# A change to a kernel

A Trainium2 kernel in raw Bass. Each change is traced through the code before it is run; then its result is given, and at the end why.

## The inputs

From the reference program:

~~~python
kernel_name = 'mk_sandwich_d2_jaxref_r8_1e5724'
~~~

The reference program's inputs, by name, type and shape:

~~~text
L0_attn_x: float32 [4, 1024, 256]
L0_attn_W: float32 [256, 768]
L0_attn_b: float32 [768]
L0_ffn_gate_W_packed: int32 [2048, 128]
L0_ffn_gate_scales: float32 [2048, 8]
L0_ffn_up_W_packed: int32 [2048, 128]
L0_ffn_up_scales: float32 [2048, 8]
L0_ffn_down_W_packed: int32 [256, 1024]
L0_ffn_down_scales: float32 [256, 64]
L1_attn_Wq: float32 [256, 256]
L1_attn_Wk: float32 [256, 256]
L1_attn_Wv: float32 [256, 256]
L1_attn_Wu: float32 [256, 256]
L1_attn_Wo: float32 [256, 256]
L1_ffn_gate_w: float32 [8, 256]
L1_ffn_gate_b: float32 [8]
L1_ffn_bias: float32 [8]
L1_ffn_w1: float32 [8, 176, 256]
L1_ffn_b1: float32 [8, 176]
L1_ffn_w2: float32 [8, 256, 176]
L1_ffn_b2: float32 [8, 256]
~~~

## The kernel

This version passes the check below. Parts that the changes do not touch are left out, as marked.

~~~python
from contextlib import ExitStack
import concourse.bass as bass
from concourse import mybir
ALU = mybir.AluOpType
ACT = mybir.ActivationFunctionType
AX_X = mybir.AxisListType.X
F32 = mybir.dt.float32
F32R = mybir.dt.float32r
I32 = mybir.dt.int32
U32 = mybir.dt.uint32
FP8 = mybir.dt.float8e4
P = 128
D = 256
KC = D // P
B = 4
TOK = 4 * 1024
NT = TOK // P
GT = 4
GW = GT * P
NG = NT // GT
ST = NT // B
MLP = 2048
FC = MLP // P
E, EH = 8, 176
MH = E * EH
MC = MH // P
HD = 16
NH = D // HD
EPS = 1e-5
CREDIT = 1
NEWTON = 3
E_BASE = 2.718281828459045
FP8_UNIT = 64.0
FRONT0 = {"A": 0, "B": NG, "C": 2 * NG, "D": 3 * NG}
UPDATE0 = {"B": 0, "C": 2 * NG, "D": 3 * NG}
G0, U0, G1, U1, O0, O1, T0, T1 = range(8)
DQ = FC
LEAD = {"B": 5, "D": 9}
def in_attention_update(g):
    return 0 if isinstance(g, int) and g == 0 else g * 2 - 1
# ... lines 41 to 44 left out
def build_program(nc, x_in, wqkv, bqkv, packed, scales, wl1, wo, w1, b1, w2, b2, gate_w, gate_b, gate_bias,
                  ident_in, mask_in, sel_in, out):
    with ExitStack() as ctx:
        def place(name, shape, dt, at):
            at = (at + 31) // 32 * 32
            size = 4
            for n in shape[1:]:
                size *= n
            assert at + size <= nc.sbuf_usable_end, (name, at + size)
            return nc.alloc_sbuf_tensor_at(name, shape, dt, offset=at), at + size
        top = nc.sbuf_base
        x, top = place("x", [P, NT, D], F32, top)
        xn, top = place("xn", [P, GT, D], F32, top)
        xh0, top = place("xh0", [P, KC, GW], F32R, top)
        xh1, top = place("xh1", [P, KC, GW], F32R, top)
        xl0, top = place("xl0", [P, KC, GW], F32R, top)
        xl1, top = place("xl1", [P, KC, GW], F32R, top)
        xh, xl = (xh0, xh1), (xl0, xl1)
        ident, top = place("ident", [P, P], F32, top)
        fstats, top = place("fstats", [P, GT, 6], F32, top)
        fmv, top = place("fmv", [P, GT, 2], F32, top)
        fvar, top = place("fvar", [P, GT], F32, top)
        frstd, top = place("frstd", [P, GT], F32, top)
        ustats, top = place("ustats", [P, GT, 6], F32, top)
        umv, top = place("umv", [P, GT, 2], F32, top)
        uvar, top = place("uvar", [P, GT], F32, top)
        urstd, top = place("urstd", [P, GT], F32, top)
        unm, top = place("unm", [P, GT], F32, top)
        neghalf, top = place("neghalf", [P, 64], F32, top)
        colsum, top = place("colsum", [P, NG, 6], F32, top)
        coltot, top = place("coltot", [P, B, 6], F32, top)
        colrn, top = place("colrn", [P, B, 4], F32, top)
        colkv, top = place("colkv", [P, B, 2], F32, top)
        colc, top = place("colc", [P, NG, 2], F32, top)
        bq, top = place("bq", [P, 6], F32, top)
        b1s, region_q = place("b1s", [P, MC], F32, top)
        qT, region_w = place("qT", [P, KC, TOK], F32, region_q)
        wch, at = place("wch", [P, KC, 4 * D], F32R, region_q)
        wcl, at = place("wcl", [P, KC, 4 * D], F32R, at)
        woh, at = place("woh", [P, KC, D], F32R, at)
        wol, at = place("wol", [P, KC, D], F32R, at)
        wcraw, at = place("wcraw", [P, KC, 5 * D], F32, region_w - KC * 5 * D * 4)
        assert at <= region_w
        sel, at = place("sel", [2 * E, MH], F32, region_q)
        selr, at = place("selr", [2 * E, MH], F32R, at)
        assert at <= region_q + 2 * KC * 4 * D * 4
        gw, at = place("gw", [P, KC, E], F32, region_w - KC * 5 * D * 4)
        gwh, at = place("gwh", [P, KC, E], F32R, at)
        gwl, at = place("gwl", [P, KC, E], F32R, at)
        gb, at = place("gb", [P, 2, E], F32, at)
        gbs, at = place("gbs", [P, E], F32, at)
        b2s, at = place("b2s", [2 * E, D], F32, at)
        b2h, at = place("b2h", [2 * E, D], F32R, at)
        b2l, at = place("b2l", [2 * E, D], F32R, at)
        score, at = place("score", [P, GT, E], F32, at)
        best, at = place("best", [P, GT, 8], F32, at)
        besti, at = place("besti", [P, GT, 8], U32, at)
        bestf, at = place("bestf", [P, GT, 8], F32, at)
        iota, at = place("iota", [P, E], F32, at)
        gap, at = place("gap", [P, GT], F32, at)
        ebase, at = place("ebase", [P, GT], F32, at)
        second, at = place("second", [P, GT], F32, at)
        denom, at = place("denom", [P, GT], F32, at)
        gate1, at = place("gate1", [P, GT], F32, at)
        gate2, at = place("gate2", [P, GT], F32, at)
        pick1, at = place("pick1", [P, GT, E], F32, at)
        pick2, at = place("pick2", [P, GT, E], F32, at)
        comb, at = place("comb", [P, GT, 2 * E], F32R, at)
        combT0, at = place("combT0", [2 * E, GW], F32R, at)
        combT1, at = place("combT1", [2 * E, GW], F32R, at)
        combT = (combT0, combT1)
        assert at <= region_w
        wah, at = place("wah", [P, KC, 3 * D], F32R, region_w)
        wal, region_f = place("wal", [P, KC, 3 * D], F32R, at)
        hid0, at = place("hid0", [P, GW], F32, region_w)
        hid1, at = place("hid1", [P, GW], F32, at)
        hh0, at = place("hh0", [P, GW], F32R, at)
        hh1, at = place("hh1", [P, GW], F32R, at)
        hl0, at = place("hl0", [P, GW], F32R, at)
        hl1, at = place("hl1", [P, GW], F32R, at)
        assert at <= region_f
        hid, hh, hl = (hid0, hid1), (hh0, hh1), (hl0, hl1)
        wfh, at = place("wfh", [P, DQ, 3, 2, P], F32R, region_f)
        wfl, region_s = place("wfl", [P, DQ, 3, 2, P], F32R, at)
        waraw, _ = place("waraw", [P, KC, 3 * D], F32, region_s - KC * 3 * D * 4)
        qh, at = place("qh", [P, KC, ST * P], F32R, region_f)
        ql, at = place("ql", [P, KC, ST * P], F32R, at)
        kvh0, at = place("kvh0", [P, 2 * D], F32R, at)
        kvh1, at = place("kvh1", [P, 2 * D], F32R, at)
        kvl0, at = place("kvl0", [P, 2 * D], F32R, at)
        kvl1, at = place("kvl1", [P, 2 * D], F32R, at)
        kvh, kvl = (kvh0, kvh1), (kvl0, kvl1)
        us, at = place("us", [P, NT, D], F32, at)
        obuf, at = place("obuf", [P, ST, D], F32, at)
        sq, at = place("sq", [P, GT, D], F32, at)
        oh, at = place("oh", [P, KC, GW], F32R, at)
        ol, at = place("ol", [P, KC, GW], F32R, at)
        state, at = place("state", [P, KC, P], F32, at)
        stateh, at = place("stateh", [P, KC, P], F32R, at)
        statel, at = place("statel", [P, KC, P], F32R, at)
        mask, at = place("mask", [P, P], F32, at)
        hsum, at = place("hsum", [P, ST * NH], F32, at)
        hrstd, at = place("hrstd", [P, ST * NH], F32, at)
        hwork, at = place("hwork", [P, ST * NH], F32, at)
        w1raw_at = region_s - KC * MH * 4
        assert at <= w1raw_at
        w1raw, _ = place("w1raw", [P, KC, MH], F32, w1raw_at)
        w2raw, _ = place("w2raw", [P, MC, D], F32, region_w)
        w1h, at = place("w1h", [P, KC, MH], F32R, region_f)
        w1l, at = place("w1l", [P, KC, MH], F32R, at)
        w2h, at = place("w2h", [P, MC, D], F32R, at)
        w2l, at = place("w2l", [P, MC, D], F32R, at)
        assert at <= w1raw_at
        pk, at = place("pk", [P, 3, P], I32, region_s)
        sc, at = place("sc", [P, 3, P], F32, at)
        code, at = place("code", [P, 3, P], I32, at)
        field, at = place("field", [P, 3, P], I32, at)
        ksb, at = place("ksb", [P, GW], F32, at)
        weight, at = place("weight", [P, 3, 2, P], F32, at)
        rT, at = place("rT", [P, KC, GW], F32, region_s)
        ry, at = place("ry", [P, GT, D], F32, at)
        ps = ctx.enter_context(nc.psum_tensor("ps", [P, 8, GW], F32))
        def token_major(bank):
            return ps[:, bank:bank + 2, :].rearrange("p b (t c) -> p (b t) c", t=2)
        tok_banks = token_major(T0)
        names = ("w1_hi w1_lo w2_hi w2_lo sel_hi rt_hi rt_lo sel_raw u_neg "
                 "waited consts x_even x_odd wa_raw pk_in sc_in wc_raw wd_raw out_stored "
                 "half_ready wa_hi wa_lo "
                 "f_stats f_mv f_var f_rstd f_xn f_turned f_hi f_lo "
                 "u_turned u_stats u_mv u_var u_rstd u_nm u_normed u_added u_scaled "
                 "proj k_copied k_done v_done q_done "
                 "dq_f dq_code dq_scale dq_w dq_hi dq_lo "
                 "col_tot col_rn col_c0 col_c "
                 "pre_ready up_ready act_done hid_ready hid_hi hid_lo down_done "
                 "acc_copied "
# ... lines 180 to 183 left out
                 ).split()
        S = {n: ctx.enter_context(nc.semaphore(n)) for n in names}
        x_loaded = (S["x_even"], S["x_odd"])
        block = ctx.enter_context(nc.Block())
        def apart(eng):
            eng.sem_inc(S["waited"], 1)
        def sequences(eng, first, last, body):
            with eng.Fori(first, last + 1) as b:
                body(b)
# ... lines 193 to 209 left out
            body(B - 1, last_b=True)
        @block.sync
        def _(sp):
            sp.dma_start(ident[:], ident_in).then_inc(S["consts"], 16)
            sp.dma_start(bq[:], bqkv).then_inc(S["consts"], 16)
            sp.dma_start(b1s[:], b1).then_inc(S["consts"], 16)
            sp.dma_start(x[:, 0:GT, :], x_in[0:GT].rearrange("t p c -> p t c")).then_inc(S["x_even"], 16)
            sp.dma_start(waraw[:], wqkv).then_inc(S["wa_raw"], 16)
            sp.dma_start(x[:, GT:2 * GT, :], x_in[GT:2 * GT].rearrange("t p c -> p t c")).then_inc(S["x_odd"], 16)
            def phase_a(b, last_b=False):
                for half in range(2):
                    g = b * 2 + half
                    if not last_b:
                        sp.wait_ge(x_loaded[half], b * 16 + 16)
                        sp.dma_start(x[:, bass.ds(g * GT + 2 * GT, GT), :],
                                     x_in[bass.ds(g * GT + 2 * GT, GT)].rearrange("t p c -> p t c")) \
                            .then_inc(x_loaded[half], 16)
                    for s in range(2):
                        step = g * 2 + s
                        sp.wait_ge(S["dq_code"], CREDIT + step)
                        sp.dma_start(pk[:], packed[bass.ds(step, 1)].rearrange("o p (m c) -> (o p) m c", m=3)) \
                            .then_inc(S["pk_in"], 16)
                        sp.wait_ge(S["dq_w"], CREDIT + step)
                        rows = scales[bass.ds(step * 8, 8)].unsqueeze(1).to_broadcast([8, 16, 3 * P])
                        sp.dma_start(sc[:].rearrange("p m c -> p (m c)"), rows).then_inc(S["sc_in"], 16)
            sequences(sp, 0, B - 2, phase_a)
            phase_a(B - 1, last_b=True)
            sp.wait_ge(S["u_scaled"], NG)
# ... lines 238 to 260 left out
        def _(pe):
            def product(dst, terms, start=True, stop=True, group_check=True):
                n = len(terms)
                for k, (ah, al, bh, bl) in enumerate(terms):
                    pe.matmul(dst, ah, bl, start=start and k == 0, stop=False, skip_group_check=not group_check)
                    pe.matmul(dst, ah, bh, start=False, stop=False, skip_group_check=not group_check)
                    last = pe.matmul(dst, al, bh, start=False, stop=stop and k == n - 1,
                                     skip_group_check=not group_check)
                return last
            def front(F, updates):
                if not (isinstance(updates, int) and updates == 0):
                    pe.wait_ge(S["u_normed"], updates)
                if not (isinstance(F, int) and F == 0):
                    pe.wait_ge(S["f_lo"], F * 2)
                pe.wait_ge(S["f_xn"], F + 1)
                for k in range(KC):
                    for t in range(GT):
                        last = pe.transpose(ps[:, T0 + k, t * P:(t + 1) * P], xn[:, t, k * P:(k + 1) * P], ident[:])
                last.then_inc(S["f_turned"], 1)
            def update_turn(updates, fronts):
                if not (isinstance(updates, int) and updates == 0):
                    pe.wait_ge(S["u_normed"], updates)
                pe.wait_ge(S["f_lo"], fronts * 2)
                for t in range(GT):
                    for k in range(KC):
                        last = pe.transpose(tok_banks[:, t, k * P:(k + 1) * P], rT[:, k, t * P:(t + 1) * P], ident[:])
                last.then_inc(S["u_turned"], 1)
            def front_ready(F):
                pe.wait_ge(S["f_hi"], F * 2 + 2)
                pe.wait_ge(S["f_lo"], F * 2 + 2)
            pe.wait_ge(S["consts"], 48)
            front(0, 0)
            pe.wait_ge(S["wa_hi"], 1)
            pe.wait_ge(S["wa_lo"], 1)
            def phase_a(b, last_b=False):
                for half in range(2):
# ... lines 297 to 300 left out
                    for n, (m, bank, reader) in enumerate(order):
# ... lines 302 to 307 left out
                        cols = slice(m * P, (m + 1) * P)
                        product(ps[:, bank, :], [(wah[:, k, cols], wal[:, k, cols], xh[half][:, k, :], xl[half][:, k, :])
                                                 for k in range(KC)]).then_inc(S["proj"], 1)
                        if n == 3 and not (last_b and half == 1):
                            front(g + 1, 0)
            sequences(pe, 0, B - 2, phase_a)
            phase_a(B - 1, last_b=True)
# ... lines 315 to 349 left out
                    last = product(ps[:, O0 + m, :], [(wfh[:, step, 2, c % 2, :], wfl[:, step, 2, c % 2, :],
                                                       hh[slot][:], hl[slot][:])], start=c == 0, stop=c == FC - 1)
                return last
            def attention_turn(g):
                pe.wait_ge(S["u_scaled"], g + 1)
                update_turn(in_attention_update(g), g + FRONT0["B"])
            def mlp_slot(g, half, c, left, prev):
                if c == 1 and prev is not None:
                    result_turn("B", prev)
                if c == 5 and left > 0:
                    attention_turn(g + 1)
                if c == 10:
                    front(g + (FRONT0["B"] + 1), g * 2 + 2 if left > 0 else 2 * NG - 1)
            attention_turn(0)
            front(FRONT0["B"], 1)
            front_ready(FRONT0["B"])
            pe.wait_ge(S["dq_hi"], DQ)
            pe.wait_ge(S["dq_lo"], CREDIT + DQ)
            run_groups(pe, LEAD["B"], FC, *hidden_layer("B", FC, mlp_pre, mlp_down, mlp_slot))
# ... lines 369 to 529 left out
            run_groups(pe, LEAD["D"], MC, *hidden_layer("D", MC, expert_pre, expert_down, expert_slot))
            result_turn("D", NG - 1, True)
        @block.scalar
        def _(act):
            def front(F, half):
                act.wait_ge(S["f_turned"], F + 1)
                for k in range(KC):
                    act.activation(xh[half][:, k, :], ps[:, T0 + k, :], ACT.Copy).then_inc(S["f_hi"], 1)
            def update(n, bank=T0):
                act.wait_ge(S["u_rstd"], n + 1)
                act.wait_ge(S["u_nm"], n + 1)
                act.wait_ge(S["u_added"], n)
                for t in range(GT):
                    last = act.activation(ry[:, t, :], token_major(bank)[:, t, :], ACT.Identity,
                                          bias=unm[:, t:t + 1], scale=urstd[:, t:t + 1])
                last.then_inc(S["u_normed"], 1)
            act.sem_inc(S["k_done"], CREDIT)
# ... lines 547 to 552 left out
            def phase_a(b, last_b=False):
                for half in range(2):
# ... lines 555 to 569 left out
                            dequant_hi(0)
                    if not (last_b and half == 1):
                        front(g + 1, 1 - half)
                    for m in range(KC):
                        act.wait_ge(S["proj"], g * 6 + (5 + m))
                        act.activation(qT[:, m, bass.ds(g * GW, GW)], ps[:, 4 + m, :], ACT.Identity,
                                       bias=bq[:, m:m + 1])
# ... lines 577 to 580 left out
            sequences(act, 0, B - 2, phase_a)
            phase_a(B - 1, last_b=True)
            def copy_acc(g, phase, n):
                act.wait_ge(S["down_done"], g * FC + FC if phase == "B" else g * MC + (NG * FC + MC))
                act.wait_ge(S["u_turned"], n)
                for m in range(KC):
                    act.activation(rT[:, m, :], ps[:, O0 + m, :], ACT.Copy).then_inc(S["acc_copied"], 1)
            def hidden_layer(phase, chunks, func, bias, slot_work):
                n0 = 0 if phase == "B" else NG * FC
                def chunk(g, half, c, left):
                    n = g * chunks + (c + n0)
                    par = (half * chunks + c) % 2
                    act.wait_ge(S["pre_ready"], n + 1)
                    act.activation(hid[par][:], ps[:, par * 2, :], func, bias=bias(c)).then_inc(S["act_done"], 1)
                    act.wait_ge(S["hid_ready"], n + 1)
                    if not (isinstance(n, int) and n < 2):
                        act.wait_ge(S["down_done"], n - 1)
                    act.activation(hh[par][:], hid[par][:], ACT.Copy).then_inc(S["hid_hi"], 1)
                return (lambda: None), chunk, slot_work
            def mlp_slot(g, half, c, left, prev):
                if c == 0 and prev is not None:
                    copy_acc(prev, "B", prev * 2 + 2)
                if c == 4 and prev is not None:
                    update(prev * 2 + 2)
                if c == 8 and left > 0:
                    update(in_attention_update(g + 1))
                if c == 12:
                    front(g + (FRONT0["B"] + 1), 1 - half)
                if c == 14 and left == 0:
                    act.wait_ge(S["wc_raw"], 32)
                    act.activation(wch[:], wcraw[:, :, 0:4 * D], ACT.Copy).then_inc(S["wc_hi"], 1)
                    act.activation(woh[:], wcraw[:, :, 4 * D:5 * D], ACT.Copy).then_inc(S["wc_hi"], 1)
            update(0)
            front(FRONT0["B"], 0)
            act.preload_act_table(ACT.Gelu_apprx_tanh)
            run_groups(act, LEAD["B"], FC, *hidden_layer("B", FC, ACT.Gelu_apprx_tanh, lambda c: 0.0, mlp_slot))
            copy_acc(NG - 1, "B", 2 * NG - 1)
            act.preload_act_table(ACT.Silu)
            def kv_u(g, t):
# ... lines 620 to 703 left out
            act.wait_ge(S["sel_raw"], 16)
            act.activation(selr[:], sel[:], ACT.Copy).then_inc(S["sel_hi"], 1)
            update(NG - 1 + UPDATE0["C"])
            run_groups(act, LEAD["D"], MC, *hidden_layer("D", MC, ACT.Silu, lambda c: b1s[:, c:c + 1], expert_slot))
            copy_acc(NG - 1, "D", NG - 1 + UPDATE0["D"])
            update(NG - 1 + UPDATE0["D"])
        @block.vector
        def _(dve):
            dve.memset(neghalf[:], -0.5).then_inc(S["half_ready"], 1)
            dve.sem_inc(S["dq_code"], CREDIT)
            dve.sem_inc(S["v_done"], CREDIT)
            dve.sem_inc(S["o_lo"], CREDIT)
            def front_stats(F, g, updates):
                dve.wait_ge(S["u_added"], updates)
                apart(dve)
                for t in range(GT):
                    last = dve.bn_stats(fstats[:, t, :], x[:, bass.ds(g * GT + t, 1), :].rearrange("p o c -> p (o c)"))
                last.then_inc(S["f_stats"], 1)
                dve.wait_ge(S["f_stats"], F + 1)
                apart(dve)
                for t in range(GT):
                    last = dve.bn_aggr(fmv[:, t, :], fstats[:, t, :])
                last.then_inc(S["f_mv"], 1)
            def front_norm(F, g):
                dve.wait_ge(S["f_rstd"], F + 1)
                dve.wait_ge(S["f_turned"], F)
                for t in range(GT):
                    last = dve.tensor_scalar(xn[:, t, :], x[:, bass.ds(g * GT + t, 1), :].rearrange("p o c -> p (o c)"),
                                             fmv[:, t, 0:1], frstd[:, t:t + 1], ALU.subtract, ALU.mult)
                last.then_inc(S["f_xn"], 1)
            def front_lo(F, half):
                for k in range(KC):
                    dve.wait_ge(S["f_hi"], F * 2 + (k + 1))
                    dve.tensor_tensor(xl[half][:, k, :], ps[:, T0 + k, :], xh[half][:, k, :].bitcast(F32),
                                      ALU.subtract).then_inc(S["f_lo"], 1)
            def update_stats(n, bank=T0):
                dve.wait_ge(S["u_turned"], n + 1)
                apart(dve)
                for t in range(GT):
                    last = dve.bn_stats(ustats[:, t, :], token_major(bank)[:, t, :])
                last.then_inc(S["u_stats"], 1)
                dve.wait_ge(S["u_stats"], n + 1)
                if not (isinstance(n, int) and n == 0):
                    dve.wait_ge(S["u_nm"], n)
                apart(dve)
                for t in range(GT):
                    last = dve.bn_aggr(umv[:, t, :], ustats[:, t, :])
                last.then_inc(S["u_mv"], 1)
            dve.wait_ge(S["x_even"], 16)
            front_stats(0, 0, 0)
            front_norm(0, 0)
            dve.wait_ge(S["wa_hi"], 1)
# ... lines 756 to 758 left out
            def phase_a(b, last_b=False):
                for half in range(2):
                    g = b * 2 + half
                    def codes(s):
                        step = g * 2 + s
                        f0 = step * 6
                        dve.wait_ge(S["sc_in"], step * 16 + 16)
                        dve.tensor_scalar(sc[:], sc[:], FP8_UNIT, None, ALU.mult).then_inc(S["dq_scale"], 1)
                        dve.wait_ge(S["pk_in"], step * 16 + 16)
                        dve.wait_ge(S["dq_w"], CREDIT + step)
                        dve.tensor_scalar(code[:], pk[:], 0x07, 2, ALU.bitwise_and, ALU.logical_shift_left) \
                            .then_inc(S["dq_f"], 1)
                        for n, (bitmask, shift) in enumerate(((0x08, 4), (0x70, 6), (0x80, 8))):
                            dve.wait_ge(S["dq_f"], f0 + (2 * n + 1))
                            dve.tensor_scalar(field[:], pk[:], bitmask, shift, ALU.bitwise_and,
                                              ALU.logical_shift_left).then_inc(S["dq_f"], 1)
                            dve.wait_ge(S["dq_f"], f0 + (2 * n + 2))
                            dve.tensor_tensor(code[:], code[:], field[:], ALU.bitwise_or) \
                                .then_inc(S["dq_f" if n < 2 else "dq_code"], 1)
                    front_next = not (last_b and half == 1)
                    if front_next:
                        gn = g + 1
# ... lines 781 to 794 left out
                    v_sum(1)
                    if front_next:
                        front_lo(gn, 1 - half)
                    codes(1)
            sequences(dve, 0, B - 2, phase_a)
            phase_a(B - 1, last_b=True)
            dve.wait_ge(S["k_done"], CREDIT + 2 * NG)
            dve.wait_ge(S["q_done"], CREDIT + 2 * NG)
            dve.wait_ge(S["v_done"], CREDIT + 2 * NG)
            sums = colsum[:].rearrange("p (b h) s -> p b h s", h=2)
            dve.tensor_tensor(coltot[:], sums[:, :, 0, :], sums[:, :, 1, :], ALU.add).then_inc(S["col_tot"], 1)
            dve.wait_ge(S["col_tot"], 1)
            dve.wait_ge(S["col_rn"], 1)
            dve.tensor_tensor(colkv[:], coltot[:, :, 4:6], colrn[:, :, 0:2], ALU.mult).then_inc(S["col_c0"], 1)
            dve.wait_ge(S["col_c0"], 1)
            factor = colc[:].rearrange("p (b h) c -> p b h c", h=2)
            for half in range(2):
                dve.tensor_tensor(factor[:, :, half, :], colkv[:], colrn[:, :, 2:4], ALU.mult).then_inc(S["col_c"], 1)
            dve.wait_ge(S["col_c"], 2)
            def scale(g, n):
                dve.wait_ge(S["u_turned"], n)
                for m in range(KC):
                    last = dve.tensor_scalar(rT[:, m, :], qT[:, m, bass.ds(g * GW, GW)],
                                             colc[:, bass.ds(g, 1), m], None, ALU.mult)
                last.then_inc(S["u_scaled"], 1)
            def hidden_layer(phase, chunks, slot_work):
                n0 = 0 if phase == "B" else NG * FC
                def chunk(g, half, c, left):
                    n = g * chunks + (c + n0)
                    par = (half * chunks + c) % 2
                    dve.wait_ge(S["act_done"], n + 1)
                    dve.wait_ge(S["up_ready"], n + 1)
                    dve.tensor_tensor(hid[par][:], hid[par][:], ps[:, par * 2 + 1, :], ALU.mult) \
                        .then_inc(S["hid_ready"], 1)
                    dve.wait_ge(S["hid_hi"], n + 1)
                    dve.tensor_tensor(hl[par][:], hid[par][:], hh[par][:].bitcast(F32), ALU.subtract) \
                        .then_inc(S["hid_lo"], 1)
                return (lambda: None), chunk, slot_work
            def mlp_slot(g, half, c, left, prev):
                if c == 3 and prev is not None:
                    update_stats(prev * 2 + 2)
                if left > 0:
                    n = g * 2 + 1
# ... lines 838 to 857 left out
                        .then_inc(S["wc_lo"], 1)
                    dve.tensor_tensor(wol[:], wcraw[:, :, 4 * D:5 * D], woh[:].bitcast(F32), ALU.subtract) \
                        .then_inc(S["wc_lo"], 1)
            scale(0, 0)
            update_stats(0)
            front_stats(FRONT0["B"], 0, 1)
            front_norm(FRONT0["B"], 0)
            front_lo(FRONT0["B"], 0)
# ... lines 866 to 919 left out
            def step(g, half, seq=None, h=None):
                first = isinstance(g, int) and g == 0
                F = g + (FRONT0["C"] + 1)
# ... lines 923 to 961 left out
            RC = 9
# ... lines 963 to 1048 left out
        def _(pool):
# ... lines 1050 to 1052 left out
            def front(F):
                pool.wait_ge(S["f_mv"], F + 1)
                pool.wait_ge(S["f_xn"], F)
                apart(pool)
                pool.tensor_scalar(fvar[:], fmv[:, :, 1], EPS, None, ALU.add).then_inc(S["f_var"], 1)
                pool.wait_ge(S["f_var"], F + 1)
                pool.tensor_tensor(frstd[:], fvar[:], neghalf[:, 0:GT], ALU.pow).then_inc(S["f_rstd"], 1)
            def update(n, g):
                pool.wait_ge(S["u_mv"], n + 1)
                apart(pool)
                pool.tensor_scalar(uvar[:], umv[:, :, 1], EPS, None, ALU.add).then_inc(S["u_var"], 1)
                pool.tensor_scalar(unm[:], umv[:, :, 0], -1.0, None, ALU.mult).then_inc(S["u_neg"], 1)
                pool.wait_ge(S["u_var"], n + 1)
                pool.tensor_tensor(urstd[:], uvar[:], neghalf[:, 0:GT], ALU.pow).then_inc(S["u_rstd"], 1)
                pool.wait_ge(S["u_neg"], n + 1)
                pool.wait_ge(S["u_rstd"], n + 1)
                pool.tensor_tensor(unm[:], unm[:], urstd[:], ALU.mult).then_inc(S["u_nm"], 1)
                pool.wait_ge(S["u_normed"], n + 1)
                apart(pool)
                xg = x[:, bass.ds(g * GT, GT), :]
                pool.tensor_tensor(xg, xg, ry[:], ALU.add).then_inc(S["u_added"], 1)
            front(0)
            def phase_a(b, last_b=False):
                for half in range(2):
                    g = b * 2 + half
                    if not (last_b and half == 1):
                        front(g + 1)
                    for s in range(2):
                        step = g * 2 + s
                        pool.wait_ge(S["dq_code"], CREDIT + step + 1)
                        pool.wait_ge(S["dq_scale"], step + 1)
                        pool.wait_ge(S["dq_lo"], CREDIT + step)
                        apart(pool)
                        low = code[:].bitcast(FP8).rearrange("p m (c e) -> p m e c", e=4)
                        for nib in range(2):
                            last = pool.tensor_tensor(weight[:, :, nib, :], low[:, :, nib, :], sc[:], ALU.mult)
                        last.then_inc(S["dq_w"], 1)
                        pool.wait_ge(S["dq_hi"], step + 1)
                        pool.tensor_tensor(wfl[:, bass.ds(step, 1)].rearrange("p o m n c -> p (o m n c)"),
                                           weight[:].rearrange("p m n c -> p (m n c)"),
                                           wfh[:, bass.ds(step, 1)].bitcast(F32).rearrange("p o m n c -> p (o m n c)"),
                                           ALU.subtract).then_inc(S["dq_lo"], 1)
            sequences(pool, 0, B - 2, phase_a)
            phase_a(B - 1, last_b=True)
            pool.wait_ge(S["col_tot"], 1)
            pool.tensor_tensor(colrn[:], coltot[:, :, 0:4], neghalf[:, 0:4 * B].rearrange("p (b s) -> p b s", b=B),
                               ALU.pow).then_inc(S["col_rn"], 1)
            update(0, 0)
            front(FRONT0["B"])
            def phase_b(b, last_b=False):
                for half in range(2):
                    g = b * 2 + half
                    last_g = last_b and half == 1
# ... lines 1106 to 1155 left out
def kernel(L0_attn_x, L0_attn_W, L0_attn_b, L0_ffn_gate_W_packed, L0_ffn_gate_scales, L0_ffn_up_W_packed,
# ... lines 1157 to 1172 left out
    arrays = {
# ... lines 1174 to 1189 left out
        "sel_in": np.tile(np.repeat(np.eye(E), EH, axis=1), (2, 1)).astype(np.float32),
# ... lines 1191 to 1193 left out
    args = [nc.dram_tensor(n, v.shape, mybir.dt.from_np(v.dtype), kind="ExternalInput").ap() for n, v in arrays.items()]
    out = nc.dram_tensor("out", (NT, P, D), F32, kind="ExternalOutput").ap()
# ... lines 1196 to 1200 left out
~~~

## The check

Each version is built for the chip and then run in the instruction-level simulator with its race detector on. The run must end, and the outputs must be finite and agree with the reference within bounds. A version can fail by a data race, a semaphore race, a deadlock, NaN or inf, wrong values, a read of memory that it has not written, or a refusal by the build. The simulator fills memory that was never written with NaN and refuses most reads of bytes that still belong to an earlier tile. The race detector takes semaphore waits and drains, with what follows from them, as order. Queue order serves between TensorE's matmuls and transposes, except in the row-tile case below; on another engine it does not order a compute instruction's write after an earlier compute instruction's read, whatever the distance. It also counts as data races, when nothing orders them, two engines on one PSUM bank and 32-partition quadrant, reads included; two matmuls from different row tiles of one tiling mode into one bank and quadrant; and two Pool instructions in which different Q7 cores both read or both write the same 16 partitions, the cores being counted from each operand's start partition. A wait on an engine's compute instruction covers its earlier compute instructions. Most reads of SBUF or PSUM bytes last written under another tensor's name are refused, padding included.

## Change 1, to the kernel above

~~~diff
--- before.py
+++ after.py
@@ -60,6 +60,8 @@
         xl0, top = place("xl0", [P, KC, GW], F32R, top)
         xl1, top = place("xl1", [P, KC, GW], F32R, top)
         xh, xl = (xh0, xh1), (xl0, xl1)
+        rT_first, _ = place("rT_first", [P, KC, GW], F32, top - 2 * KC * GW * 4)
+        ry_first, _ = place("ry_first", [P, GT, D], F32, top - 4 * KC * GW * 4)
         ident, top = place("ident", [P, P], F32, top)
         fstats, top = place("fstats", [P, GT, 6], F32, top)
         fmv, top = place("fmv", [P, GT, 2], F32, top)
@@ -155,8 +157,11 @@
         w2h, at = place("w2h", [P, MC, D], F32R, at)
         w2l, at = place("w2l", [P, MC, D], F32R, at)
         assert at <= w1raw_at
-        pk, at = place("pk", [P, 3, P], I32, region_s)
-        sc, at = place("sc", [P, 3, P], F32, at)
+        pk0, at = place("pk0", [P, 3, P], I32, region_s)
+        pk1, at = place("pk1", [P, 3, P], I32, at)
+        sc0, at = place("sc0", [P, 3, P], F32, at)
+        sc1, at = place("sc1", [P, 3, P], F32, at)
+        pk, sc = (pk0, pk1), (sc0, sc1)
         code, at = place("code", [P, 3, P], I32, at)
         field, at = place("field", [P, 3, P], I32, at)
         ksb, at = place("ksb", [P, GW], F32, at)
@@ -168,12 +173,12 @@
             return ps[:, bank:bank + 2, :].rearrange("p b (t c) -> p (b t) c", t=2)
         tok_banks = token_major(T0)
         names = ("w1_hi w1_lo w2_hi w2_lo sel_hi rt_hi rt_lo sel_raw u_neg "
-                 "waited consts x_even x_odd wa_raw pk_in sc_in wc_raw wd_raw out_stored "
+                 "waited consts x_even x_odd wa_raw pk_even pk_odd sc_even sc_odd wc_raw wd_raw out_stored "
                  "half_ready wa_hi wa_lo "
                  "f_stats f_mv f_var f_rstd f_xn f_turned f_hi f_lo "
                  "u_turned u_stats u_mv u_var u_rstd u_nm u_normed u_added u_scaled "
                  "proj k_copied k_done v_done q_done "
-                 "dq_f dq_code dq_scale dq_w dq_hi dq_lo "
+                 "dq_f dq_code dq_w dq_hi dq_lo "
                  "col_tot col_rn col_c0 col_c "
                  "pre_ready up_ready act_done hid_ready hid_hi hid_lo down_done "
                  "acc_copied "
@@ -184,6 +189,8 @@
                  ).split()
         S = {n: ctx.enter_context(nc.semaphore(n)) for n in names}
         x_loaded = (S["x_even"], S["x_odd"])
+        pk_loaded = (S["pk_even"], S["pk_odd"])
+        sc_loaded = (S["sc_even"], S["sc_odd"])
         block = ctx.enter_context(nc.Block())
         def apart(eng):
             eng.sem_inc(S["waited"], 1)
@@ -210,12 +217,19 @@
             body(B - 1, last_b=True)
         @block.sync
         def _(sp):
+            def load_step(step, s):
+                sp.dma_start(pk[s][:], packed[bass.ds(step, 1)].rearrange("o p (m c) -> (o p) m c", m=3)) \
+                    .then_inc(pk_loaded[s], 16)
+                rows = scales[bass.ds(step * 8, 8)].unsqueeze(1).to_broadcast([8, 16, 3 * P])
+                sp.dma_start(sc[s][:].rearrange("p m c -> p (m c)"), rows).then_inc(sc_loaded[s], 16)
+            sp.dma_start(x[:, 0:GT, :], x_in[0:GT].rearrange("t p c -> p t c")).then_inc(S["x_even"], 16)
+            sp.dma_start(waraw[:], wqkv).then_inc(S["wa_raw"], 16)
             sp.dma_start(ident[:], ident_in).then_inc(S["consts"], 16)
             sp.dma_start(bq[:], bqkv).then_inc(S["consts"], 16)
             sp.dma_start(b1s[:], b1).then_inc(S["consts"], 16)
-            sp.dma_start(x[:, 0:GT, :], x_in[0:GT].rearrange("t p c -> p t c")).then_inc(S["x_even"], 16)
-            sp.dma_start(waraw[:], wqkv).then_inc(S["wa_raw"], 16)
             sp.dma_start(x[:, GT:2 * GT, :], x_in[GT:2 * GT].rearrange("t p c -> p t c")).then_inc(S["x_odd"], 16)
+            for s in range(2):
+                load_step(s, s)
             def phase_a(b, last_b=False):
                 for half in range(2):
                     g = b * 2 + half
@@ -224,14 +238,12 @@
                         sp.dma_start(x[:, bass.ds(g * GT + 2 * GT, GT), :],
                                      x_in[bass.ds(g * GT + 2 * GT, GT)].rearrange("t p c -> p t c")) \
                             .then_inc(x_loaded[half], 16)
-                    for s in range(2):
-                        step = g * 2 + s
-                        sp.wait_ge(S["dq_code"], CREDIT + step)
-                        sp.dma_start(pk[:], packed[bass.ds(step, 1)].rearrange("o p (m c) -> (o p) m c", m=3)) \
-                            .then_inc(S["pk_in"], 16)
-                        sp.wait_ge(S["dq_w"], CREDIT + step)
-                        rows = scales[bass.ds(step * 8, 8)].unsqueeze(1).to_broadcast([8, 16, 3 * P])
-                        sp.dma_start(sc[:].rearrange("p m c -> p (m c)"), rows).then_inc(S["sc_in"], 16)
+                    if not (last_b and half == 1):
+                        for s in range(2):
+                            step = g * 2 + s
+                            sp.wait_ge(S["dq_w"], step + (CREDIT + 1))
+                            apart(sp)
+                            load_step(step + 2, s)
             sequences(sp, 0, B - 2, phase_a)
             phase_a(B - 1, last_b=True)
             sp.wait_ge(S["u_scaled"], NG)
@@ -277,17 +289,20 @@
                     for t in range(GT):
                         last = pe.transpose(ps[:, T0 + k, t * P:(t + 1) * P], xn[:, t, k * P:(k + 1) * P], ident[:])
                 last.then_inc(S["f_turned"], 1)
-            def update_turn(updates, fronts):
+            def update_turn(updates, fronts, src=rT):
                 if not (isinstance(updates, int) and updates == 0):
                     pe.wait_ge(S["u_normed"], updates)
                 pe.wait_ge(S["f_lo"], fronts * 2)
                 for t in range(GT):
                     for k in range(KC):
-                        last = pe.transpose(tok_banks[:, t, k * P:(k + 1) * P], rT[:, k, t * P:(t + 1) * P], ident[:])
+                        last = pe.transpose(tok_banks[:, t, k * P:(k + 1) * P], src[:, k, t * P:(t + 1) * P], ident[:])
                 last.then_inc(S["u_turned"], 1)
             def front_ready(F):
                 pe.wait_ge(S["f_hi"], F * 2 + 2)
                 pe.wait_ge(S["f_lo"], F * 2 + 2)
+            def attention_turn(g, src=rT):
+                pe.wait_ge(S["u_scaled"], g + 1)
+                update_turn(in_attention_update(g), g + FRONT0["B"], src)
             pe.wait_ge(S["consts"], 48)
             front(0, 0)
             pe.wait_ge(S["wa_hi"], 1)
@@ -308,6 +323,8 @@
                         cols = slice(m * P, (m + 1) * P)
                         product(ps[:, bank, :], [(wah[:, k, cols], wal[:, k, cols], xh[half][:, k, :], xl[half][:, k, :])
                                                  for k in range(KC)]).then_inc(S["proj"], 1)
+                        if n == 1 and last_b and half == 1:
+                            attention_turn(0, rT_first)
                         if n == 3 and not (last_b and half == 1):
                             front(g + 1, 0)
             sequences(pe, 0, B - 2, phase_a)
@@ -350,9 +367,6 @@
                     last = product(ps[:, O0 + m, :], [(wfh[:, step, 2, c % 2, :], wfl[:, step, 2, c % 2, :],
                                                        hh[slot][:], hl[slot][:])], start=c == 0, stop=c == FC - 1)
                 return last
-            def attention_turn(g):
-                pe.wait_ge(S["u_scaled"], g + 1)
-                update_turn(in_attention_update(g), g + FRONT0["B"])
             def mlp_slot(g, half, c, left, prev):
                 if c == 1 and prev is not None:
                     result_turn("B", prev)
@@ -360,7 +374,6 @@
                     attention_turn(g + 1)
                 if c == 10:
                     front(g + (FRONT0["B"] + 1), g * 2 + 2 if left > 0 else 2 * NG - 1)
-            attention_turn(0)
             front(FRONT0["B"], 1)
             front_ready(FRONT0["B"])
             pe.wait_ge(S["dq_hi"], DQ)
@@ -535,12 +548,12 @@
                 act.wait_ge(S["f_turned"], F + 1)
                 for k in range(KC):
                     act.activation(xh[half][:, k, :], ps[:, T0 + k, :], ACT.Copy).then_inc(S["f_hi"], 1)
-            def update(n, bank=T0):
+            def update(n, bank=T0, dst=ry):
                 act.wait_ge(S["u_rstd"], n + 1)
                 act.wait_ge(S["u_nm"], n + 1)
                 act.wait_ge(S["u_added"], n)
                 for t in range(GT):
-                    last = act.activation(ry[:, t, :], token_major(bank)[:, t, :], ACT.Identity,
+                    last = act.activation(dst[:, t, :], token_major(bank)[:, t, :], ACT.Identity,
                                           bias=unm[:, t:t + 1], scale=urstd[:, t:t + 1])
                 last.then_inc(S["u_normed"], 1)
             act.sem_inc(S["k_done"], CREDIT)
@@ -570,6 +583,8 @@
                             dequant_hi(0)
                     if not (last_b and half == 1):
                         front(g + 1, 1 - half)
+                    else:
+                        update(0, dst=ry_first)
                     for m in range(KC):
                         act.wait_ge(S["proj"], g * 6 + (5 + m))
                         act.activation(qT[:, m, bass.ds(g * GW, GW)], ps[:, 4 + m, :], ACT.Identity,
@@ -581,17 +596,18 @@
             sequences(act, 0, B - 2, phase_a)
             phase_a(B - 1, last_b=True)
             def copy_acc(g, phase, n):
+                scale = FP8_UNIT * FP8_UNIT if phase == "B" else 1.0
                 act.wait_ge(S["down_done"], g * FC + FC if phase == "B" else g * MC + (NG * FC + MC))
                 act.wait_ge(S["u_turned"], n)
                 for m in range(KC):
-                    act.activation(rT[:, m, :], ps[:, O0 + m, :], ACT.Copy).then_inc(S["acc_copied"], 1)
-            def hidden_layer(phase, chunks, func, bias, slot_work):
+                    act.activation(rT[:, m, :], ps[:, O0 + m, :], ACT.Copy, scale=scale).then_inc(S["acc_copied"], 1)
+            def hidden_layer(phase, chunks, func, bias, scale, slot_work):
                 n0 = 0 if phase == "B" else NG * FC
                 def chunk(g, half, c, left):
                     n = g * chunks + (c + n0)
                     par = (half * chunks + c) % 2
                     act.wait_ge(S["pre_ready"], n + 1)
-                    act.activation(hid[par][:], ps[:, par * 2, :], func, bias=bias(c)).then_inc(S["act_done"], 1)
+                    act.activation(hid[par][:], ps[:, par * 2, :], func, bias=bias(c), scale=scale).then_inc(S["act_done"], 1)
                     act.wait_ge(S["hid_ready"], n + 1)
                     if not (isinstance(n, int) and n < 2):
                         act.wait_ge(S["down_done"], n - 1)
@@ -610,10 +626,9 @@
                     act.wait_ge(S["wc_raw"], 32)
                     act.activation(wch[:], wcraw[:, :, 0:4 * D], ACT.Copy).then_inc(S["wc_hi"], 1)
                     act.activation(woh[:], wcraw[:, :, 4 * D:5 * D], ACT.Copy).then_inc(S["wc_hi"], 1)
-            update(0)
             front(FRONT0["B"], 0)
             act.preload_act_table(ACT.Gelu_apprx_tanh)
-            run_groups(act, LEAD["B"], FC, *hidden_layer("B", FC, ACT.Gelu_apprx_tanh, lambda c: 0.0, mlp_slot))
+            run_groups(act, LEAD["B"], FC, *hidden_layer("B", FC, ACT.Gelu_apprx_tanh, lambda c: 0.0, FP8_UNIT, mlp_slot))
             copy_acc(NG - 1, "B", 2 * NG - 1)
             act.preload_act_table(ACT.Silu)
             def kv_u(g, t):
@@ -704,13 +719,12 @@
             act.wait_ge(S["sel_raw"], 16)
             act.activation(selr[:], sel[:], ACT.Copy).then_inc(S["sel_hi"], 1)
             update(NG - 1 + UPDATE0["C"])
-            run_groups(act, LEAD["D"], MC, *hidden_layer("D", MC, ACT.Silu, lambda c: b1s[:, c:c + 1], expert_slot))
+            run_groups(act, LEAD["D"], MC, *hidden_layer("D", MC, ACT.Silu, lambda c: b1s[:, c:c + 1], 1.0, expert_slot))
             copy_acc(NG - 1, "D", NG - 1 + UPDATE0["D"])
             update(NG - 1 + UPDATE0["D"])
         @block.vector
         def _(dve):
             dve.memset(neghalf[:], -0.5).then_inc(S["half_ready"], 1)
-            dve.sem_inc(S["dq_code"], CREDIT)
             dve.sem_inc(S["v_done"], CREDIT)
             dve.sem_inc(S["o_lo"], CREDIT)
             def front_stats(F, g, updates):
@@ -749,6 +763,29 @@
                 for t in range(GT):
                     last = dve.bn_aggr(umv[:, t, :], ustats[:, t, :])
                 last.then_inc(S["u_mv"], 1)
+            def scale(g, n, dst=rT):
+                dve.wait_ge(S["u_turned"], n)
+                for m in range(KC):
+                    last = dve.tensor_scalar(dst[:, m, :], qT[:, m, bass.ds(g * GW, GW)],
+                                             colc[:, bass.ds(g, 1), m], None, ALU.mult)
+                last.then_inc(S["u_scaled"], 1)
+            def column_totals(b0, b1):
+                dve.wait_ge(S["k_done"], CREDIT + 4 * b1)
+                dve.wait_ge(S["q_done"], CREDIT + 4 * b1)
+                dve.wait_ge(S["v_done"], CREDIT + 4 * b1)
+                sums = colsum[:].rearrange("p (b h) s -> p b h s", h=2)[:, b0:b1]
+                dve.tensor_tensor(coltot[:, b0:b1], sums[:, :, 0, :], sums[:, :, 1, :], ALU.add).then_inc(S["col_tot"], 1)
+            def column_factors(b0, b1, done):
+                dve.wait_ge(S["col_tot"], done)
+                dve.wait_ge(S["col_rn"], done)
+                dve.tensor_tensor(colkv[:, b0:b1], coltot[:, b0:b1, 4:6], colrn[:, b0:b1, 0:2], ALU.mult) \
+                    .then_inc(S["col_c0"], 1)
+                dve.wait_ge(S["col_c0"], done)
+                factor = colc[:].rearrange("p (b h) c -> p b h c", h=2)[:, b0:b1]
+                for half in range(2):
+                    dve.tensor_tensor(factor[:, :, half, :], colkv[:, b0:b1], colrn[:, b0:b1, 2:4], ALU.mult) \
+                        .then_inc(S["col_c"], 1)
+                dve.wait_ge(S["col_c"], done * 2)
             dve.wait_ge(S["x_even"], 16)
             front_stats(0, 0, 0)
             front_norm(0, 0)
@@ -761,20 +798,21 @@
                     g = b * 2 + half
                     def codes(s):
                         step = g * 2 + s
-                        f0 = step * 6
-                        dve.wait_ge(S["sc_in"], step * 16 + 16)
-                        dve.tensor_scalar(sc[:], sc[:], FP8_UNIT, None, ALU.mult).then_inc(S["dq_scale"], 1)
-                        dve.wait_ge(S["pk_in"], step * 16 + 16)
+                        f0 = step * 4
+                        dve.wait_ge(pk_loaded[s], g * 16 + 16)
+                        dve.tensor_scalar(field[:], pk[s][:], 0xF0, 4, ALU.bitwise_and, ALU.logical_shift_left) \
+                            .then_inc(S["dq_f"], 1)
+                        dve.wait_ge(S["dq_f"], f0 + 1)
                         dve.wait_ge(S["dq_w"], CREDIT + step)
-                        dve.tensor_scalar(code[:], pk[:], 0x07, 2, ALU.bitwise_and, ALU.logical_shift_left) \
+                        dve.scalar_tensor_tensor(code[:], pk[s][:], 0x0F, field[:], ALU.bitwise_and, ALU.bitwise_or) \
                             .then_inc(S["dq_f"], 1)
-                        for n, (bitmask, shift) in enumerate(((0x08, 4), (0x70, 6), (0x80, 8))):
-                            dve.wait_ge(S["dq_f"], f0 + (2 * n + 1))
-                            dve.tensor_scalar(field[:], pk[:], bitmask, shift, ALU.bitwise_and,
-                                              ALU.logical_shift_left).then_inc(S["dq_f"], 1)
-                            dve.wait_ge(S["dq_f"], f0 + (2 * n + 2))
-                            dve.tensor_tensor(code[:], code[:], field[:], ALU.bitwise_or) \
-                                .then_inc(S["dq_f" if n < 2 else "dq_code"], 1)
+                        dve.wait_ge(S["dq_f"], f0 + 2)
+                        dve.tensor_scalar(field[:], code[:], 0x707, 2, ALU.bitwise_and, ALU.logical_shift_left) \
+                            .then_inc(S["dq_f"], 1)
+                        dve.tensor_scalar(code[:], code[:], 0x808, 4, ALU.bitwise_and, ALU.logical_shift_left) \
+                            .then_inc(S["dq_f"], 1)
+                        dve.wait_ge(S["dq_f"], f0 + 4)
+                        dve.tensor_tensor(code[:], code[:], field[:], ALU.bitwise_or).then_inc(S["dq_code"], 1)
                     front_next = not (last_b and half == 1)
                     if front_next:
                         gn = g + 1
@@ -795,28 +833,17 @@
                     v_sum(1)
                     if front_next:
                         front_lo(gn, 1 - half)
+                    else:
+                        update_stats(0)
                     codes(1)
+                    if last_b and half == 0:
+                        column_totals(0, 1)
+                        column_factors(0, 1, 1)
+                        dve.wait_ge(S["proj"], 42)
+                        scale(0, 0, rT_first)
             sequences(dve, 0, B - 2, phase_a)
             phase_a(B - 1, last_b=True)
-            dve.wait_ge(S["k_done"], CREDIT + 2 * NG)
-            dve.wait_ge(S["q_done"], CREDIT + 2 * NG)
-            dve.wait_ge(S["v_done"], CREDIT + 2 * NG)
-            sums = colsum[:].rearrange("p (b h) s -> p b h s", h=2)
-            dve.tensor_tensor(coltot[:], sums[:, :, 0, :], sums[:, :, 1, :], ALU.add).then_inc(S["col_tot"], 1)
-            dve.wait_ge(S["col_tot"], 1)
-            dve.wait_ge(S["col_rn"], 1)
-            dve.tensor_tensor(colkv[:], coltot[:, :, 4:6], colrn[:, :, 0:2], ALU.mult).then_inc(S["col_c0"], 1)
-            dve.wait_ge(S["col_c0"], 1)
-            factor = colc[:].rearrange("p (b h) c -> p b h c", h=2)
-            for half in range(2):
-                dve.tensor_tensor(factor[:, :, half, :], colkv[:], colrn[:, :, 2:4], ALU.mult).then_inc(S["col_c"], 1)
-            dve.wait_ge(S["col_c"], 2)
-            def scale(g, n):
-                dve.wait_ge(S["u_turned"], n)
-                for m in range(KC):
-                    last = dve.tensor_scalar(rT[:, m, :], qT[:, m, bass.ds(g * GW, GW)],
-                                             colc[:, bass.ds(g, 1), m], None, ALU.mult)
-                last.then_inc(S["u_scaled"], 1)
+            column_totals(1, B)
             def hidden_layer(phase, chunks, slot_work):
                 n0 = 0 if phase == "B" else NG * FC
                 def chunk(g, half, c, left):
@@ -831,6 +858,8 @@
                         .then_inc(S["hid_lo"], 1)
                 return (lambda: None), chunk, slot_work
             def mlp_slot(g, half, c, left, prev):
+                if c == 2 and prev is None:
+                    column_factors(1, B, 2)
                 if c == 3 and prev is not None:
                     update_stats(prev * 2 + 2)
                 if left > 0:
@@ -858,8 +887,6 @@
                         .then_inc(S["wc_lo"], 1)
                     dve.tensor_tensor(wol[:], wcraw[:, :, 4 * D:5 * D], woh[:].bitcast(F32), ALU.subtract) \
                         .then_inc(S["wc_lo"], 1)
-            scale(0, 0)
-            update_stats(0)
             front_stats(FRONT0["B"], 0, 1)
             front_norm(FRONT0["B"], 0)
             front_lo(FRONT0["B"], 0)
@@ -1057,7 +1084,7 @@
                 pool.tensor_scalar(fvar[:], fmv[:, :, 1], EPS, None, ALU.add).then_inc(S["f_var"], 1)
                 pool.wait_ge(S["f_var"], F + 1)
                 pool.tensor_tensor(frstd[:], fvar[:], neghalf[:, 0:GT], ALU.pow).then_inc(S["f_rstd"], 1)
-            def update(n, g):
+            def update(n, g, result=ry):
                 pool.wait_ge(S["u_mv"], n + 1)
                 apart(pool)
                 pool.tensor_scalar(uvar[:], umv[:, :, 1], EPS, None, ALU.add).then_inc(S["u_var"], 1)
@@ -1070,7 +1097,12 @@
                 pool.wait_ge(S["u_normed"], n + 1)
                 apart(pool)
                 xg = x[:, bass.ds(g * GT, GT), :]
-                pool.tensor_tensor(xg, xg, ry[:], ALU.add).then_inc(S["u_added"], 1)
+                pool.tensor_tensor(xg, xg, result[:], ALU.add).then_inc(S["u_added"], 1)
+            def column_rn(b0, b1, done):
+                pool.wait_ge(S["col_tot"], done)
+                pool.tensor_tensor(colrn[:, b0:b1], coltot[:, b0:b1, 0:4],
+                                   neghalf[:, 0:4 * (b1 - b0)].rearrange("p (b s) -> p b s", s=4),
+                                   ALU.pow).then_inc(S["col_rn"], 1)
             front(0)
             def phase_a(b, last_b=False):
                 for half in range(2):
@@ -1078,27 +1110,28 @@
                     if not (last_b and half == 1):
                         front(g + 1)
                     for s in range(2):
+                        if last_b and half == 1 and s == 1:
+                            update(0, 0, ry_first)
                         step = g * 2 + s
-                        pool.wait_ge(S["dq_code"], CREDIT + step + 1)
-                        pool.wait_ge(S["dq_scale"], step + 1)
+                        pool.wait_ge(S["dq_code"], step + 1)
+                        pool.wait_ge(sc_loaded[s], g * 16 + 16)
                         pool.wait_ge(S["dq_lo"], CREDIT + step)
                         apart(pool)
                         low = code[:].bitcast(FP8).rearrange("p m (c e) -> p m e c", e=4)
                         for nib in range(2):
-                            last = pool.tensor_tensor(weight[:, :, nib, :], low[:, :, nib, :], sc[:], ALU.mult)
+                            last = pool.tensor_tensor(weight[:, :, nib, :], low[:, :, nib, :], sc[s][:], ALU.mult)
                         last.then_inc(S["dq_w"], 1)
                         pool.wait_ge(S["dq_hi"], step + 1)
                         pool.tensor_tensor(wfl[:, bass.ds(step, 1)].rearrange("p o m n c -> p (o m n c)"),
                                            weight[:].rearrange("p m n c -> p (m n c)"),
                                            wfh[:, bass.ds(step, 1)].bitcast(F32).rearrange("p o m n c -> p (o m n c)"),
                                            ALU.subtract).then_inc(S["dq_lo"], 1)
+                    if last_b and half == 0:
+                        column_rn(0, 1, 1)
             sequences(pool, 0, B - 2, phase_a)
             phase_a(B - 1, last_b=True)
-            pool.wait_ge(S["col_tot"], 1)
-            pool.tensor_tensor(colrn[:], coltot[:, :, 0:4], neghalf[:, 0:4 * B].rearrange("p (b s) -> p b s", b=B),
-                               ALU.pow).then_inc(S["col_rn"], 1)
-            update(0, 0)
             front(FRONT0["B"])
+            column_rn(1, B, 2)
             def phase_b(b, last_b=False):
                 for half in range(2):
                     g = b * 2 + half
~~~

### Trace

1. The diff in order.
- `rT_first` and `ry_first` are placed over part of xh0 to xl1.
- `pk` and `sc` each become two buffers at `region_s`. The semaphores `pk_in`, `sc_in` and `dq_scale` go, and even/odd load semaphores come.
- SP preloads steps 0 and 1, then refills after `dq_w`.
- PE moves `attention_turn(0)` into group 7 of phase A, with source `rT_first`.
- ACT moves `update(0)` to the same group. `copy_acc` gains a scale of 4096 and the phase B hidden activation gains 64.
- DVE loses the `dq_code` credit. Column totals and factors are split into batch 0 and batches 1 to 3. `scale(0, ...)` moves earlier, and `codes` is rewritten with `field`, `code` and `dq_f` at four increments per step.
- Pool moves `update(0, 0)`, splits the column pow, and reads `sc[s]`.

2. Aliases. KC*GW*4 = 4096 bytes. After xl1, `top - 8192` is xl0 and `top - 16384` is xh0. GT*D*4 is also 4096, so both new tensors cover exactly one old tensor. Does anything still use xh0 or xl0? Group 6 (half 0) is the last user, and `proj` reaches 7*6 = 42 at its end; DVE waits `S["proj"], 42` before writing `rT_first`. ACT writes `ry_first` only after `u_rstd`, which follows `u_mv`, `u_turned` and `u_scaled`. The next `front(FRONT0["B"], 0)` and `front_lo(FRONT0["B"], 0)` rewrite the two buffers. They need `f_turned` 9, hence `f_xn` 9, hence `front_stats` behind `u_added` 1, which follows Pool's read of `ry_first`. PE's transposes of `rT_first` precede its own front transposes, so xl0 is free as well. The aliases close.

3. Space. Relative to `nc.sbuf_base`: x 32768, xn 4096, the four xh/xl 16384 and ident 512 make 53760. The small tensors with 32-byte rounding bring `region_q` to 54956. qT from 54976 ends at 87744, wah and wal end at 100032, and wfh and wfl end at 198336. Then come pk0, pk1, sc0, sc1, code and field at 1536 each, ksb 2048 and weight 3072: 14336 in all, ending at 212672. The Trainium skill's SBUF page gives about 208 KiB usable, 212992 bytes, leaving 320 bytes for the base. The base is not printed. This is a tight fit with no refusal shown.

4. Column work. `column_totals(0, 1)` waits for CREDIT+4 on three semaphores, meaning groups 0 and 1. The other call waits for CREDIT+16, as `CREDIT + 2 * NG` did. For batch 0 the pow operands are all [P, 1, 4], and the factor operands are [P, 1, 2]. `col_rn` counts 1 then 2, `col_c` 2 then 4. The `neghalf` slice for b0=1 is 12 wide, giving [P, 3, 4]. Shapes and counts agree.

5. Can the moved turn deadlock? In group 7 at n == 1, PE waits `u_scaled` 1. DVE gives it at the end of group 6, after `col_rn` 1. Pool gives that after step 13, which needs `dq_hi` 14 from ACT. The `dequant_hi` lines are left out; no printed line makes group 6's conversion wait on group 7. In group 7 DVE does `update_stats(0)` before `codes(1)`, and Pool does step 14, then `update(0, 0, ry_first)`, then step 15. ACT's update waits only on Pool's `u_rstd` and `u_nm`. No printed cycle appears. The T0/T1 banks are free at `f_lo` 16, which `update_turn` waits for with fronts = 8.

6. Loads. Steps 0 and 1 go to slots 0 and 1. Step 2's load waits `dq_w` 2, which is CREDIT plus step 0's increment, so Pool has read sc0. DVE's reads of pk0 preceded `dq_code` 1, on which that Pool work waited. At g = 6 SP loads steps 14 and 15, and group 7 loads nothing. The DVE and Pool waits for group g are `g * 16 + 16`. Each of these pk and sc semaphores has one load in flight at a time, as the DMA warning advises. The slots close.

7. Scaling. The gate product lacks 64, supplied as `scale=FP8_UNIT` inside Gelu. Up and down each lack 64, supplied by `FP8_UNIT * FP8_UNIT` in `copy_acc`. Phase D passes 1.0. Values agree.

8. Code arithmetic. For a byte p, `field` is the high nibble at bits 8 to 11, and `code` then holds the low nibble at 0 to 3 as well. Mask 0x707 shifted by 2 gives bits 2-4 and 10-12. Mask 0x808 shifted by 4 gives bits 7 and 15. The removed sequence gave the same positions. The Trainium skill's DVE operand page says bit ops and logical shifts are exact on raw bits, immediates included.

9. Order inside `codes`, at step 0 (f0 = 0). Instruction 1 writes `field`, making `dq_f` 1. After `wait_ge(dq_f, 1)`, instruction 2 writes `code`, making it 2. After `wait_ge(dq_f, f0 + 2)`, instruction 3 is `dve.tensor_scalar(field[:], code[:], 0x707, 2, ...)`: it reads `code` and makes `dq_f` 3. Instruction 4 follows directly: `dve.tensor_scalar(code[:], code[:], 0x808, 4, ...)`. It writes the whole of `code`. Is that write ordered after instruction 3's read? The last wait before it is for 2, met by instruction 2. The wait for `f0 + 4` stands after instruction 4. Both run on DVE, where queue order does not order a write after an earlier read by the check's rule. Instruction 4's own in-place read does not cover instruction 3's read. Nothing else lies between them. The removed code waited before each overwrite of `field`, `f0 + (2 * n + 1)`, which was the increment of the OR that had read it. This pair is open at every step, 0 to 15.

10. Instruction 1 of the next step writes `field`, which the previous OR read. The `dq_w` wait that would cover it, through `dq_code` and Pool, now comes after instruction 1. The `pk_loaded` wait reaches back only to step-2. Waits in lines left out could close this one, so it is only a possible second fault.

11. Weighing. The unordered overwrite of `code` by instruction 4 against instruction 3's read is certain on every schedule and first occurs at step 0. The 320-byte margin is a possible build refusal resting on an unprinted base. The forecast is that the race detector reports a data race on `code`.

Verdict before the run: it fails with a data race (chance of passing: 6 in 100).

### Result

The version passed the check.

## Why change 1 passed

A near version deadlocked:

~~~text
DeadlockException: Deadlock detected!
simulate(): machine quiescent with 5 timeline(s) still parked — deadlock:
  Core 0: PL waits for DVE, DVE waits for ACT, ACT waits for PL.
  The program has branches, so an instruction said to be still to come may never run.
  Core 0: PL is stuck at I-9210 (FusedRegOps, just before kernel.py:1118): dq_code (Sem147) is 1 and must be >= 2. DVE I-6002 (TensorTensor, kernel.py:814) adds 1 on each pass of its loop, and DVE is stuck in that loop at I-9142; 7 more instructions would add to it.
[cut]
~~~

From that version to this one:

~~~diff
--- before.py
+++ after.py
@@ -242,6 +242,6 @@
                         for s in range(2):
                             step = g * 2 + s
-                            sp.wait_ge(S["dq_code"], step + 1)
                             sp.wait_ge(S["dq_w"], step + (CREDIT + 1))
+                            apart(sp)
                             load_step(step + 2, s)
             sequences(sp, 0, B - 2, phase_a)
@@ -770,5 +770,5 @@
                                              colc[:, bass.ds(g, 1), m], None, ALU.mult)
                 last.then_inc(S["u_scaled"], 1)
-            def column_factors(b0, b1, done):
+            def column_totals(b0, b1):
                 dve.wait_ge(S["k_done"], CREDIT + 4 * b1)
                 dve.wait_ge(S["q_done"], CREDIT + 4 * b1)
@@ -776,4 +776,5 @@
                 sums = colsum[:].rearrange("p (b h) s -> p b h s", h=2)[:, b0:b1]
                 dve.tensor_tensor(coltot[:, b0:b1], sums[:, :, 0, :], sums[:, :, 1, :], ALU.add).then_inc(S["col_tot"], 1)
+            def column_factors(b0, b1, done):
                 dve.wait_ge(S["col_tot"], done)
                 dve.wait_ge(S["col_rn"], done)
@@ -837,4 +838,5 @@
                     codes(1)
                     if last_b and half == 0:
+                        column_totals(0, 1)
                         column_factors(0, 1, 1)
                         dve.wait_ge(S["proj"], 42)
@@ -842,5 +844,5 @@
             sequences(dve, 0, B - 2, phase_a)
             phase_a(B - 1, last_b=True)
-            column_factors(1, B, 2)
+            column_totals(1, B)
             def hidden_layer(phase, chunks, slot_work):
                 n0 = 0 if phase == "B" else NG * FC
@@ -857,4 +859,6 @@
                 return (lambda: None), chunk, slot_work
             def mlp_slot(g, half, c, left, prev):
+                if c == 2 and prev is None:
+                    column_factors(1, B, 2)
                 if c == 3 and prev is not None:
                     update_stats(prev * 2 + 2)
@@ -1110,5 +1114,5 @@
                             update(0, 0, ry_first)
                         step = g * 2 + s
-                        pool.wait_ge(S["dq_code"], CREDIT + step + 1)
+                        pool.wait_ge(S["dq_code"], step + 1)
                         pool.wait_ge(sc_loaded[s], g * 16 + 16)
                         pool.wait_ge(S["dq_lo"], CREDIT + step)
~~~

The easiest place to break is the removed `dve.sem_inc(S["dq_code"], CREDIT)`. `dq_code` now rises only by the final OR of `codes`, so it is 1 after step 0 and `step + 1` after each step. Pool's `pool.wait_ge(S["dq_code"], step + 1)` matches that.

The near version kept `CREDIT + step + 1`. With CREDIT = 1, Pool asks for 2 at step 0, before its own step 0 increment of `dq_w`. Its message says exactly this: `dq_code` "is 1 and must be >= 2", with PL waiting for DVE, DVE for ACT and ACT for PL. ACT's wait on Pool is likely the dequantisation behind `dq_w`; its lines are not printed. The deciding rule is the code's own count.

SP's refill keeps its order through `dq_w` at `step + 2`: Pool's increment follows its `dq_code` wait, and so DVE's reads of `pk[s]`.

The pair on `code` was not reported: the 0x707 instruction reads it, and the 0x808 instruction reads and overwrites it with no wait between. The stated rule about a write after an earlier read seems to cover it. Likely the in-place read over the same bytes is why the pair was not reported, but no run isolates this. For the chip, the Trainium skill calls the VectorE queue strict FIFO and says a next op does not start until the pipe empties, but it adds that an op which is not held starts earlier; the pass does not settle it.

The trace in hindsight. Step 9 decided the forecast. It took `dve.tensor_scalar(code[:], code[:], 0x808, 4, ...)` as unordered after the 0x707 read and said that its "own in-place read does not cover instruction 3's read". That was asserted without a line or rule for an in-place write. The stated rule points the way step 9 went, but the result contradicts the report forecast from it. The pass shows only that this detector does not report the pair that step 9 called "open at every step" and step 11 "certain on every schedule"; no wait or drain between the two instructions closes it, and why it is not reported is not shown. Step 9 also misdescribes the removed code: at n = 0 its wait `f0 + 1` was met by the 0x07 instruction on `code`, not by an OR that had read `field`; only n = 1 and n = 2 waited for such an OR.

Step 10's possible second fault on `field` was not reported in this passing version either.

No step paired Pool's changed `dq_code` wait with the removed credit. Step 1 listed the credit and step 6 used "`dq_code` 1" in passing. Counting 1 against `step + 1` at step 0 would have closed the place where the near version hung. The space sum of step 3, 212672 bytes before the base, recounts correctly.

To carry over. When a change removes an initial credit from a semaphore, recount every wait on that semaphore at the first trip. When the only suspicion is an in-place VectorE write after a VectorE read of the same bytes, do not rate the race as certain.
